# A change to a kernel

A Trainium2 kernel in raw Bass. Each change is traced through the code before it is run; then its result is given, and at the end why.

## The inputs

The reference program's inputs, by name, type and shape:

~~~text
L0_attn_x: float32 [2, 1024, 256]
L0_attn_W_key: float32 [64, 256]
L0_attn_W_value: float32 [64, 256]
L0_attn_W_output: float32 [256, 64]
L0_attn_W_shift: float32 [256, 256]
L0_attn_gate: float32 [256]
L0_attn_time_decay: float32 [64]
L0_attn_time_first: float32 [64]
L0_attn_ln_gamma: float32 [256]
L0_attn_ln_beta: float32 [256]
L0_ffn_W0: float32 [1024, 256]
L0_ffn_bias0: float32 [1024]
L0_ffn_W1: float32 [256, 1024]
L0_ffn_bias1: float32 [256]
L1_attn_Wq: float32 [256, 256]
L1_attn_bq: float32 [256]
L1_attn_Wk: float32 [256, 256]
L1_attn_bk: float32 [256]
L1_attn_Wv: float32 [256, 256]
L1_attn_bv: float32 [256]
L1_attn_Wo: float32 [256, 256]
L1_attn_bo: float32 [256]
L1_ffn_gate_w: float32 [8, 256]
L1_ffn_expert_fc1: float32 [8, 176, 256]
L1_ffn_expert_fc2: float32 [8, 176, 256]
L1_ffn_expert_proj: float32 [8, 256, 176]
L1_ffn_shared_fc1: float32 [704, 256]
L1_ffn_shared_fc2: float32 [704, 256]
L1_ffn_shared_proj: float32 [256, 704]
L1_ffn_shared_gate_w: float32 [1, 256]
~~~

## The kernel

This version passes the check below. Parts that the changes do not touch are left out, as marked.

~~~python
from contextlib import ExitStack
import math
import numpy as np
import concourse.bass as bass
from concourse import mybir
F32, F16 = mybir.dt.float32, mybir.dt.float16
ALU, ACT, AX = mybir.AluOpType, mybir.ActivationFunctionType, mybir.AxisListType
P = 128
B, T, D = 2, 1024, 256
KD = D // P
GT = 4
GW = GT * P
NG = B * T // GW
# ... lines 14 to 21 left out
H = 16
# ... lines 23 to 25 left out
QH = 4
NQ = B * H // QH
# ... lines 28 to 35 left out
WS = 2.0 ** 8
US = 2.0 ** 4
CS = 2.0 ** 8
SEL = US / (WS * CS)
# ... lines 40 to 53 left out
WCOLS = O_AO + KD * D
# ... lines 55 to 63 left out
def block_kernel(nc, x_in, w_in, small_in, rows_in, ident_in, sel_in, order_in, masks_in, alibi_in, out):
    ctx = ExitStack()
    with ctx:
        def sb(name, shape, dt):
            return ctx.enter_context(nc.sbuf_tensor(name, shape, dt))
        def sem(name):
            return ctx.enter_context(nc.semaphore(name))
# ... lines 71 to 87 left out
        xTh = sb("xTh", [P, KD, NG * GW], F16)
        xTl = sb("xTl", [P, KD, NG * GW], F16)
        n32 = sb("n32", [P, GT, D], F32)
        nh = sb("nh", [P, GT, D], F16)
        nl = sb("nl", [P, GT, D], F16)
# ... lines 93 to 97 left out
        wh = sb("wh", [P, WCOLS], F16)
        wl = sb("wl", [P, WCOLS], F16)
# ... lines 100 to 103 left out
        ident = sb("ident", [P, P], F16)
        ident32 = sb("ident32", [P, P], F32)
        sel = sb("sel", [2 * NR, MC * P], F16)
        order = sb("order", [P, NE], F32)
        hT = sb("hT", [P, FC, GW], F16)
        t16 = sb("t16", [P, 2, 2 * D], F16)
        sg = moe_part("sg", [P, 2, GW], F32)
        pr = moe_part("pr", [P, 2, GW], F32)
        u32 = moe_part("u32", [P, 2, GW], F32)
        uh = moe_part("uh", [P, 2, GW], F16)
        ul = moe_part("ul", [P, 2, GW], F16)
# ... lines 115 to 124 left out
        ch = sb("ch", [P, GT, 2 * NR], F16)
        cT = sb("cT", [2 * NR, GW], F16)
        omg = wkv_part("omg", [P, D], F32)
        gsc = wkv_part("gsc", [P, D], F32)
        R = wkv_part("R", [P, 2, GT, D], F32)
        z = wkv_part("z", [P, 2, GT, D], F32)
        zh = wkv_part("zh", [P, 2, GT, D], F16)
        zl = wkv_part("zl", [P, 2, GT, D], F16)
        zTh = wkv_part("zTh", [P, 2, KD, GW], F16)
        zTl = wkv_part("zTl", [P, 2, KD, GW], F16)
# ... lines 135 to 138 left out
        ka = wkv_part("ka", [P, GW], F32)
        eg = ka[:, 0:D]
        ev = wkv_part("ev", [P, GW], F32)
        kb = wkv_part("kb", [P, GW], F32)
        wkv = wkv_part("wkv", [P, GW], F32)
        decayw = wkv_part("decayw", [P, GW], F32)
        st32 = wkv_part("st32", [P, GW], F32)
        sth = wkv_part("sth", [P, GW], F16)
        stl = wkv_part("stl", [P, GW], F16)
        decay = sb("decay", [P, 1], F32)
        nu = sb("nu", [P, 1], F32)
        def by_chunk(v):
            return v.rearrange("p (q j c) -> p q j c", q=QC, j=QH)
        qop = [by_chunk(att_part("qop", [P, QC * QH * 512], F16)), by_chunk(xTh[:].rearrange("p k c -> p (k c)"))]
        kop = [by_chunk(att_part("kop", [P, QC * QH * 512], F16)), by_chunk(xTl[:].rearrange("p k c -> p (k c)"))]
        vals = att_part("vals", [P, B * 2 * TT * HH * VW], F32)
        vals_by = vals.rearrange("p (m t h c) -> p m t h c", m=B * 2, t=TT, h=HH)
        prob_t = att_part("prob_t", [P, 2, QH * 512], F32).rearrange("p a (j c) -> p a j c", j=QH)
        rest = prob_t.rearrange("p a j c -> p (a j c)")
# ... lines 158 to 163 stand in the diff
        vq = hT[:, 1:1 + 2 * TT * QH * VW * 2 // GW + 1, :].rearrange("p a b -> p (a b)").bitcast(F32)[
            :, 0:2 * TT * QH * VW].rearrange("p (a t r) -> p a t r", a=2, t=TT)
        mT = hT[0:MU // QC, 0, :].rearrange("p (a h c) -> p a h c", a=2, h=QC)
        masks = sb("masks", [P, 2, P], F16)
        rec = sb("rec", [P, GT, QH], F32)
        bq4 = sb("bq4", [P, KD], F32)
        low_banks = [ctx.enter_context(nc.psum_tensor(f"bank{i}", [P, 512], F32)) for i in range(2)]
        mid = ctx.enter_context(nc.psum_tensor("mid", [P, 4, 512], F32))
        bank = [low_banks[0][:], low_banks[1][:]] + [mid[:, i, :] for i in range(4)]
        ybank = ctx.enter_context(nc.psum_tensor("ybank", [P, 2, 512], F32))
        tp = bank[0].bitcast(F16).rearrange("p (k c) -> p k c", k=KD)
        order4 = order[:].unsqueeze(1).to_broadcast([P, GT, NE])
# ... lines 176 to 181 stand in the diff
        const_done = sem("const_done")
        w_in_done = [sem(f"w_in_done{i}") for i in range(RING)]
        w_high = sem("w_high")
        w_low = sem("w_low")
        set_done = sem("set_done")
        pool_set = sem("pool_set")
        x_done = sem("x_done")
        stat_done = sem("stat_done")
# ... lines 190 to 196 left out
        nl_done = sem("nl_done")
# ... lines 198 to 203 left out
        y_ready = sem("y_ready")
# ... lines 205 to 277 left out
        att_done = sem("att_done")
        ah_done = sem("ah_done")
        al_done = sem("al_done")
        ath_ready = sem("ath_ready")
        atl_ready = sem("atl_ready")
        aTh_done = sem("aTh_done")
        aTl_done = sem("aTl_done")
        ob_done = sem("ob_done")
        op_dram = nc.dram_tensor("scratch_operands", [2, B * 2, KR * HH, T], F16).ap()
        RT_STEPS = 16
        def tokens(g, t=0, n=GW):
            return bass.ds(g * GW + t * P, n)
        def tiles(g, t=0, n=GT):
            return bass.ds(g * GT + t, n)
# ... lines 292 to 295 left out
        def pe_transpose_high(pe, n):
            pe.wait_ge(nh_done, n + 1)
            for t in range(GT):
                for k in range(KD):
                    last = nc.tensor.transpose(tp[:, k, t * P:(t + 1) * P], nh[:, t, k * P:(k + 1) * P], ident[:])
            last.then_inc(th_ready, 1)
        def pe_transpose_low(pe, n, ns):
            pe.wait_ge(nl_done, ns + 1)
            pe.wait_ge(xTh_done, n + 1)
            for t in range(GT):
                for k in range(KD):
                    last = nc.tensor.transpose(tp[:, k, t * P:(t + 1) * P], nl[:, t, k * P:(k + 1) * P], ident[:])
            last.then_inc(tl_ready, 1)
        def pe_router(pe, ns, g):
            pe.wait_ge(xTl_done, ns + 1)
            for t in range(GT):
                for i, (xs, ws) in enumerate(((xTh, wh), (xTh, wl), (xTl, wh))):
                    for k in range(KD):
                        last = nc.tensor.matmul(bank[0][:, t * NR:(t + 1) * NR], xs[:, k, tokens(g, t, P)],
                                                W(ws, O_RT + k * NR, NR), start=(i == 0 and k == 0),
                                                stop=(i == 2 and k == KD - 1))
            last.then_inc(rt_ready, 1)
        def pe_transpose_routes(pe, m):
            pe.wait_ge(ch_done, m + 1)
            for t in range(GT):
                last = nc.tensor.transpose(tp[0:2 * NR, 0, t * P:(t + 1) * P], ch[:, t, :], ident[:])
            last.then_inc(ct_ready, 1)
        def pe_ffn(pe, n, f, g, steps):
            pe.wait_ge(xTh_done, n + 1)
            def hidden(c):
                for k in range(KD):
                    for i, ws in enumerate((wh, wl)):
                        last = nc.tensor.matmul(bank[2 + c % 4], W(ws, O_W0 + k * FF + c * P, P),
                                                xTh[:, k, tokens(g)], start=(k == 0 and i == 0),
                                                stop=(k == KD - 1 and i == 1))
                last.then_inc(h_ready, 1)
            def project(c):
                pe.wait_ge(gelu_done, FC * f + c + 1)
                if c == 0:
                    pe.wait_ge(x_done, n + 1)
                    pe.wait_ge(w_low, 5)
                for t in range(GT):
                    for i, ws in enumerate((wh, wl)):
                        last = nc.tensor.matmul(ybank[:, t // 2, (t % 2) * D:(t % 2 + 1) * D],
                                                hT[:, c, t * P:(t + 1) * P], W(ws, O_W1 + c * D, D),
                                                start=(c == 0 and i == 0 and t % 2 == 0),
                                                stop=(c == FC - 1 and i == 1), skip_group_check=True)
                if c == FC - 1:
                    last.then_inc(y_ready, 1)
            for c in range(FC):
# ... lines 346 to 348 left out
                for step in steps.get(c, ()):
                    step(pe)
            project(FC - 2)
            project(FC - 1)
        def pe_moe(pe, n, ns, m, g, steps):
            def hidden(c):
                rows_ = P if c < MC - 1 else ML
                for off, bk in ((O_F1, bank[2 + c % 2]), (O_F2, bank[4 + c % 2])):
                    for k in range(KD):
                        for i, (ws, xs) in enumerate(((wh, xTh), (wh, xTl), (wl, xTh))):
                            last = nc.tensor.matmul(bk[0:rows_, :], W(ws, off + k * FM + c * P, rows_),
                                                    xs[:, k, tokens(g)], start=(k == 0 and i == 0),
# ... lines 361 to 365 left out
                nc.tensor.matmul(bank[1][0:rows_, :], sel[:, c * P:c * P + rows_], cT[:],
                                 start=True, stop=True).then_inc(C_ready, 1)
            def project(c):
                rows_ = P if c < MC - 1 else ML
                pe.wait_ge(ul_done, MC * m + c + 1)
                if c == 0:
                    pe.wait_ge(x_done, n + 1)
                for t in range(GT):
                    for i, (us, ws) in enumerate(((uh, wh), (uh, wl), (ul, wh))):
                        last = nc.tensor.matmul(ybank[:, t // 2, (t % 2) * D:(t % 2 + 1) * D],
                                                us[0:rows_, c % 2, t * P:(t + 1) * P],
                                                W(ws, O_PR + c * D, D, rows_),
                                                start=(c == 0 and i == 0 and t % 2 == 0),
                                                stop=(c == MC - 1 and i == 2), skip_group_check=True)
                if c == MC - 1:
                    last.then_inc(y_ready, 1)
# ... lines 382 to 384 left out
            for c in range(MC):
# ... lines 386 to 388 left out
                for step in steps.get(c, ()):
                    step(pe)
            project(MC - 1)
        def pe_wkv(pe, b):
# ... lines 393 to 396 left out
            pe.wait_ge(x_done, n + 1)
            for j in range(2):
                for t in range(GT):
                    for i, (xs, ws) in enumerate(((xTh, wh), (xTh, wl), (xTl, wh))):
                        for k in range(KD):
                            last = nc.tensor.matmul(y_of[j][:, t // 2, (t % 2) * D:(t % 2 + 1) * D],
                                                    xs[:, k, bass.ds((2 * b + 1 - j) * GW + t * P, P)],
                                                    W(ws, O_SH + k * D, D),
                                                    start=(i == 0 and k == 0), stop=(i == 2 and k == KD - 1))
                last.then_inc(sh_ready, 1)
            for parts, banks, done, ready in ((zh, zth_bank, zh_done, zth_ready), (zl, ztl_bank, zl_done, ztl_ready)):
                for j in range(2):
# ... lines 409 to 411 left out
                    for t in range(GT):
                        for k in range(KD):
                            last = nc.tensor.transpose(banks[j][:, k, t * P:(t + 1) * P],
                                                       parts[:, j, t, k * P:(k + 1) * P], ident[:])
                    last.then_inc(ready, 1)
            for j in range(2):
                pe.wait_ge(zTh_done, q + j + 1)
                pe.wait_ge(zTl_done, q + j + 1)
                for off, bk in ((O_WK, bank[4]), (O_WV, bank[5])):
                    for k in range(KD):
                        for i, (ws, zs) in enumerate(((wh, zTh), (wh, zTl), (wl, zTh))):
                            last = nc.tensor.matmul(bk[j * NST:(j + 1) * NST, :], W(ws, off + k * NST, NST),
# ... lines 424 to 430 left out
            pe.sem_inc(pe_carrier, 1)
            nc.tensor.matmul(bank[1][NST:2 * NST, 0:1], ident32[0:NST, 0:NST], st32[0:NST, GW - 1:GW],
                             start=True, stop=True).then_inc(carry_ready, 1)
            for j in range(2):
# ... lines 435 to 437 left out
                for t in range(GT):
                    for i, (ss, ws) in enumerate(((sth, wh), (sth, wl), (stl, wh))):
                        last = nc.tensor.matmul(y_of[j][:, t // 2, (t % 2) * D:(t % 2 + 1) * D],
                                                ss[rows_, t * P:(t + 1) * P], ws[rows_, O_WO:O_WO + D],
                                                start=(i == 0), stop=(i == 2))
                last.then_inc(y_ready, 1)
# ... lines 444 to 447 left out
        def act_round(act, n):
            act.wait_ge(n32_done, n + 1)
            if not isinstance(n, int) or n:
                act.wait_ge(th_ready, n)
            nc.scalar.copy(nh[:], n32[:]).then_inc(nh_done, 1)
        def act_high_out(act, n, g):
            act.wait_ge(th_ready, n + 1)
            nc.scalar.copy(xTh[:, :, tokens(g)], tp).then_inc(xTh_done, 1)
# ... lines 456 to 458 left out
        def act_routes_out(act, m):
            act.wait_ge(ct_ready, m + 1)
            nc.scalar.copy(cT[:], tp[0:2 * NR, 0, :]).then_inc(cT_done, 1)
        def act_weights(act, r, j):
            act.wait_ge(w_in_done[j], 16 * (r + 1))
            nc.scalar.activation(wh[:, bass.ds((RING * r + j) * WCH, WCH)], stage[:, j, :], ACT.Copy,
                                 scale=WS).then_inc(w_high, 1)
        def act_ffn(act, f, steps):
            for c in range(FC):
                act.wait_ge(h_ready, FC * f + c + 1)
                nc.scalar.activation(hT[:, c, :], bank[2 + c % 4], ACT.Gelu, bias=small[:, S_B0 + c:S_B0 + c + 1],
                                     scale=1 / WS).then_inc(gelu_done, 1)
                for step in steps.get(c, ()):
                    step(act)
        def act_moe(act, m, steps):
            for c in range(MC):
                rows_ = P if c < MC - 1 else ML
                act.wait_ge(h1_ready, MC * m + c + 1)
                nc.scalar.activation(sg[0:rows_, c % 2, :], bank[2 + c % 2][0:rows_, :], ACT.Silu,
                                     scale=1 / WS).then_inc(silu_done, 1)
                act.wait_ge(u32_done, MC * m + c + 1)
                nc.scalar.copy(uh[0:rows_, c % 2, :], u32[0:rows_, c % 2, :]).then_inc(uh_done, 1)
                for step in steps.get(c, ()):
                    step(act)
        def act_wkv(act, b):
            n, q = 4 + 2 * b, 2 * b
            for j in range(2):
                act.wait_ge(zn_done, q + j + 1)
                nc.scalar.copy(zh[:, j, :, :], z[:, j, :, :]).then_inc(zh_done, 1)
            for j in range(2):
                act.wait_ge(zth_ready, q + j + 1)
                nc.scalar.copy(zTh[:, j, :, :], zth_bank[j]).then_inc(zTh_done, 1)
            act_round(act, n + 2)
            act.wait_ge(kv_ready, b + 1)
            nc.scalar.activation(ka[:], bank[4], ACT.Exp, scale=-1 / WS).then_inc(ek_done, 1)
# ... lines 494 to 496 left out
            for j in range(2):
                rows_ = slice(j * NST, (j + 1) * NST)
                act.wait_ge(st_done, q + j + 1)
                nc.scalar.copy(sth[rows_, :], st32[rows_, :]).then_inc(sth_done, 1)
                if j == 0:
                    act_round(act, n + 3)
            act_high_out(act, n + 3, (q + 3) % NG)
        def dve_normalise(dve, n, g, first=False):
            dve_moments(dve, n, g, first)
            dve_scale(dve, n, g)
        def dve_moments(dve, n, g, first=False):
            dve.wait_ge(x_done, 1 if first else n - 2)
            for t in range(GT):
                last = nc.vector.bn_stats(stat[:, t, :], x[:, tiles(g, t, 1), :])
            last.then_inc(stat_done, 1)
            dve.wait_ge(stat_done, n + 1)
            dve.sem_inc(wait_carrier, 1)
# ... lines 514 to 518 left out
        def dve_scale(dve, n, g, skipped=None):
# ... lines 520 to 524 left out
            for t in range(GT):
                last = nc.vector.tensor_scalar(n32[:, t, :], x[:, tiles(g, t, 1), :], mv[:, t, 0:1], rstd[:, t:t + 1],
                                               ALU.subtract, ALU.mult)
            last.then_inc(n32_done, 1)
        def dve_low(dve, n, ns):
            dve.wait_ge(nh_done, n + 1)
            if not isinstance(ns, int) or ns:
                dve.wait_ge(tl_ready, ns)
            nc.vector.tensor_tensor(nl[:], n32[:], nh[:], ALU.subtract).then_inc(nl_done, 1)
        def dve_low_out(dve, ns, g):
            dve.wait_ge(tl_ready, ns + 1)
            nc.vector.tensor_copy(xTl[:, :, tokens(g)], tp).then_inc(xTl_done, 1)
# ... lines 537 to 540 left out
        def dve_routes(dve, m):
            at = [0]
            def step(ins):
                at[0] += 1
                ins.then_inc(rt_step, 1)
                dve.wait_ge(rt_step, RT_STEPS * m + at[0])
# ... lines 547 to 549 left out
            step(nc.vector.tensor_scalar(lg[:], bank[0][:, 0:GT * NR].rearrange("p (t r) -> p t r", r=NR), 1 / WS,
                                         None, ALU.mult))
            step(nc.vector.tensor_reduce(mx[:], lg[:, :, 0:NE], AX.X, ALU.max))
            step(nc.vector.tensor_scalar(dl[:, :, NE:NR], lg[:, :, NE:NR], -1.0, None, ALU.mult))
            nc.vector.tensor_tensor(dl[:, :, 0:NE], lg[:, :, 0:NE], wide(mx[:]), ALU.subtract).then_inc(dl_done, 1)
            dve.wait_ge(er_done, m + 1)
            step(nc.vector.tensor_reduce(mx[:], er[:, :, 0:NE], AX.X, ALU.add))
            step(nc.vector.reciprocal(mx[:], mx[:]))
            step(nc.vector.tensor_tensor(prob[:], er[:, :, 0:NE], wide(mx[:]), ALU.mult))
            step(nc.vector.tensor_reduce(mx[:], prob[:], AX.X, ALU.max))
            step(nc.vector.tensor_tensor(s1[:], prob[:], wide(mx[:]), ALU.is_equal))
            step(nc.vector.tensor_tensor(pm[:], s1[:], order4, ALU.mult))
            step(nc.vector.tensor_reduce(mx[:], pm[:], AX.X, ALU.max))
            step(nc.vector.tensor_tensor(s1[:], pm[:], wide(mx[:]), ALU.is_equal))
            step(nc.vector.scalar_tensor_tensor(pm[:], s1[:], -2.0, prob[:], ALU.mult, ALU.add))
            step(nc.vector.tensor_reduce(mx[:], pm[:], AX.X, ALU.max))
            step(nc.vector.tensor_tensor(s2[:], pm[:], wide(mx[:]), ALU.is_equal))
            step(nc.vector.tensor_tensor(s2[:], s2[:], order4, ALU.mult))
            step(nc.vector.tensor_reduce(mx[:], s2[:], AX.X, ALU.max))
# ... lines 569 to 583 left out
            nc.vector.tensor_tensor(ch[:, :, NR:2 * NR], comb[:], ch[:, :, 0:NR], ALU.subtract).then_inc(ch_done, 1)
        def dve_weights(dve, r, j):
            dve.wait_ge(w_high, RING * r + j + 1)
            c = bass.ds((RING * r + j) * WCH, WCH)
            nc.vector.scalar_tensor_tensor(wl[:, c], stage[:, j, :], WS, wh[:, c], ALU.mult,
                                           ALU.subtract).then_inc(w_low, 1)
        def dve_ffn_sum(dve, n, f, g):
            dve.wait_ge(y_ready, n + 1)
            for h in range(2):
                nc.vector.scalar_tensor_tensor(t16[:, h, :].rearrange("p (t d) -> p t d", t=2),
                                               ybank[:, h, :].rearrange("p (t d) -> p t d", t=2), 1 / WS,
                                               row(R_B1, 2), ALU.mult, ALU.add).then_inc(t16_done, 1)
            for h in range(2):
                dve.wait_ge(t16_done, 2 * f + h + 1)
                xs = x[:, tiles(g, 2 * h, 2), :]
                last = nc.vector.scalar_tensor_tensor(xs, t16[:, h, :].rearrange("p (t d) -> p t d", t=2), 0.5, xs,
                                                      ALU.mult, ALU.add)
            last.then_inc(x_done, 1)
        def dve_sum(dve, n, g, factor, y=ybank):
            dve.wait_ge(y_ready, n + 1)
            for h in range(2):
                xs = x[:, tiles(g, 2 * h, 2), :]
                last = nc.vector.scalar_tensor_tensor(xs, y[:, h, :].rearrange("p (t d) -> p t d", t=2), factor, xs,
                                                      ALU.mult, ALU.add)
            last.then_inc(x_done, 1)
        def dve_moe(dve, m, steps):
            for c in range(MC):
# ... lines 611 to 613 left out
                nc.vector.tensor_tensor(pr[0:rows_, c % 2, :], bank[4 + c % 2][0:rows_, :], sg[0:rows_, c % 2, :],
                                        ALU.mult).then_inc(pr_done, 1)
                dve.wait_ge(pr_done, MC * m + c + 1)
                nc.vector.tensor_tensor(u32[0:rows_, c % 2, :], bank[1][0:rows_, :], pr[0:rows_, c % 2, :],
                                        ALU.mult).then_inc(u32_done, 1)
                for step in steps.get(c, ()):
                    step(dve)
        def dve_wkv(dve, b):
            n, q = 4 + 2 * b, 2 * b
            na, nb, ga, gb = n + 2, n + 3, (q + 2) % NG, (q + 3) % NG
            for j in range(2):
# ... lines 625 to 637 left out
                dve.sem_inc(wait_carrier, 1)
# ... lines 639 to 643 left out
            for j in range(2):
                for t in range(GT):
                    last = nc.vector.scalar_tensor_tensor(z[:, j, t, :], z[:, j, t, :], zmv[:, j, t, 0:1],
                                                          rows[:, R_GAM, :], ALU.subtract, ALU.mult)
# ... lines 648 to 654 left out
            for j in range(2):
                dve.wait_ge(zh_done, q + j + 1)
                nc.vector.tensor_tensor(zl[:, j, :, :], z[:, j, :, :], zh[:, j, :, :], ALU.subtract).then_inc(zl_done, 1)
# ... lines 658 to 663 left out
            dve_low(dve, na, q + 2)
# ... lines 665 to 671 left out
            nc.vector.scalar_tensor_tensor(wkv[:], bank[5], 1 / WS, ev[:], ALU.mult, ALU.mult).then_inc(wkv_done, 1)
# ... lines 673 to 677 left out
            nc.vector.tensor_tensor_scan(st32[NST:2 * NST, :], decayw[NST:2 * NST, :], wkv[NST:2 * NST, :],
                                         bank[1][NST:2 * NST, 0:1], ALU.mult, ALU.add).then_inc(st_done, 1)
            for j in range(2):
                rows_ = slice(j * NST, (j + 1) * NST)
                dve.wait_ge(sth_done, q + j + 1)
                nc.vector.tensor_tensor(stl[rows_, :], st32[rows_, :], sth[rows_, :], ALU.subtract).then_inc(stl_done, 1)
                if j == 0:
                    dve_skip(dve, nb, 1)
            dve_low(dve, nb, q + 3)
            for j in range(2):
                dve_sum(dve, n + j, 2 * b + j, 1 / WS, y_of[j])
# ... lines 689 to 692 left out
        def pool_moe(pool, m, steps):
            for c in range(MC):
                rows_ = P if c < MC - 1 else ML
                pool.wait_ge(uh_done, MC * m + c + 1)
                nc.gpsimd.tensor_tensor(ul[0:rows_, c % 2, :], u32[0:rows_, c % 2, :], uh[0:rows_, c % 2, :],
                                        ALU.subtract).then_inc(ul_done, 1)
                for step in steps.get(c, ()):
                    step(pool)
# ... lines 701 to 712 left out
        def pe_qkv(pe, n, ns, a, g):
            pe.wait_ge(xTh_done, n + 1)
            pe.wait_ge(xTl_done, ns + 1)
            for i, off in enumerate((O_AQ, O_AK)):
                for m in range(KD):
# ... lines 718 to 720 left out
                    for k in range(KD):
                        for j, (ws, xs) in enumerate(((wh, xTh), (wh, xTl), (wl, xTh))):
                            last = nc.tensor.matmul(bank[2 + o % 2], W(ws, off + k * D + m * P, P),
                                                    xs[:, k, tokens(g)], start=(k == 0 and j == 0),
# ... lines 725 to 728 left out
            for t in range(GT):
                for j, (xs, ws) in enumerate(((xTh, wh), (xTh, wl), (xTl, wh))):
                    for k in range(KD):
                        last = nc.tensor.matmul(ybank[:, t // 2, (t % 2) * D:(t % 2 + 1) * D], xs[:, k, tokens(g, t, P)],
                                                W(ws, O_AV + k * D, D), start=(j == 0 and k == 0),
                                                stop=(j == 2 and k == KD - 1))
            last.then_inc(v_ready, 1)
        def act_qkv(act, a):
            for o in range(4):
# ... lines 738 to 741 left out
                nc.scalar.activation(p32[:, o % 2, :], bank[2 + o % 2], ACT.Identity,
                                     bias=bq4[:, m:m + 1] if q else small[:, S_BK + m:S_BK + m + 1],
                                     scale=SS / math.sqrt(DH) / WS if q else 1 / WS).then_inc(p32_done, 1)
                act.wait_ge(p32_done, 4 * a + o + 1)
                act.wait_ge(scratch_done[o % 2], 48 * (2 * a + o // 2 + 1))
                nc.scalar.copy(psplit[:, o % 2, 0, :], p32[:, o % 2, :]).then_inc(ph_done, 1)
        def dve_qkv(dve, a, b, j):
            for o in range(4):
                dve.wait_ge(ph_done, 4 * a + o + 1)
                nc.vector.tensor_tensor(psplit[:, o % 2, 1, :], p32[:, o % 2, :], psplit[:, o % 2, 0, :],
                                        ALU.subtract).then_inc(pl_done, 1)
            dve.wait_ge(v_ready, a + 1)
            for t in range(GT):
                for m in range(2):
                    last = nc.vector.scalar_tensor_tensor(
                        vals_by[:, bass.ds(2 * b + m, 1), j * GT + t, :, 0:DH].rearrange("p m h c -> p (m h) c"),
                        ybank[:, t // 2, (t % 2) * D + m * P:(t % 2) * D + (m + 1) * P].rearrange(
                            "p (h c) -> p h c", h=HH), 1 / WS,
# ... lines 760 to 762 left out
        def sp_qkv(sp, a, b, j):
            for o in range(4):
                for part, done in ((0, ph_done), (1, pl_done)):
                    sp.wait_ge(done, 4 * a + o + 1 + 2 * part)
                    for place in PLACES[o // 2][part]:
                        row0 = (4 + place * DH) * HH
                        dst = op_dram[o // 2, bass.ds(2 * b + o % 2, 1), row0:row0 + P, j * GW:(j + 1) * GW]
# ... lines 770 to 783 left out
        def pe_max_block(pe, u, par, v):
            j, qt = block_of(v)
            pe.wait_ge(mx_done, MU * u + v + 1)
            dst = mid[:, 2 * (v % 2):2 * (v % 2) + 2, :]
# ... lines 788 to 792 left out
            nc.tensor.matmul(dst[:, qt // 4, (qt % 4) * P:(qt % 4 + 1) * P], ident[:], masks[:, 0, :],
                             start=False, stop=True, skip_group_check=True).then_inc(s_ready, 1)
        def dve_max_block(dve, u, v):
            qt = block_of(v)[1]
            dve.wait_ge(s_ready, MU * u + v + 1)
            flat = mid[:, 2 * (v % 2):2 * (v % 2) + 2, :].rearrange("p a b -> p (a b)")
# ... lines 799 to 805 left out
        def pe_max_end(pe, u, h):
            pe.wait_ge(mneg_done, 2 * u + h + 1)
            if h:
                pe.wait_ge(att_done, 2 * u + 1)
# ... lines 810 to 812 left out
            nc.tensor.transpose(ybank[0:HEAVY, 1, 0:P // 2].bitcast(F16), mneg[:, h, :], ident[:]).then_inc(mt_ready, 1)
        def act_max_end(act, u, par, h):
            act.wait_ge(mt_ready, 2 * u + h + 1)
            nc.scalar.copy(mT[:, par, h, :], ybank[0:HEAVY, 1, 0:P // 2].bitcast(F16)).then_inc(mT_done, 1)
# ... lines 817 to 820 left out
        def pe_scores(pe, u, par, s, j):
# ... lines 822 to 826 left out
            last = nc.tensor.matmul(bank[e % 2][:, c0:512],
# ... lines 828 to 830 left out
            if diag:
                last = nc.tensor.matmul(bank[e % 2][:, c0:c0 + P], ident[:], masks[:, 1, :], start=False, stop=True,
                                        skip_group_check=True)
            last.then_inc(st_ready, 1)
        def act_exp(act, u, s):
            c0 = span(s)
            act.wait_ge(pv_done, NS * u + s + 1)
            for j in range(QH):
                e = QH * s + j
                act.wait_ge(st_ready, QH * NS * u + e + 1)
                nc.scalar.activation(prob_t[:, s % 2, j, c0:512], bank[e % 2][:, c0:512], ACT.Exp,
                                     scale=1 / SS).then_inc(exp_done, 1)
        def pe_values(pe, u, par, s):
# ... lines 844 to 846 left out
            for j in range(QH):
                last = nc.tensor.matmul(ybank[32 * j:32 * j + VW, 0, c0:512],
# ... lines 849 to 852 left out
        def act_out(act, u, i):
            act.wait_ge(pv_done, NS * u + (HALF, NS)[i] + 2)
            nc.scalar.copy(o32, ybank[:, 0, :]).then_inc(o32_done, 1)
        def pe_out(pe, u, i):
            pe.wait_ge(o32_done, 2 * u + i + 1)
            for t in range(GT):
                last = nc.tensor.transpose(ybank[:, 1, t * P:(t + 1) * P], o32[:, t * P:(t + 1) * P], ident32[:])
            last.then_inc(ot_ready, 1)
        def dve_out(dve, u, i):
            dve.wait_ge(ot_ready, 2 * u + i + 1)
            ot = ybank[:, 1, :].rearrange("p (t j c) -> p t j c", t=GT, j=QH)
            nc.vector.reciprocal(rec[:], ot[:, :, :, DH]).then_inc(rec_done, 1)
            dve.wait_ge(rec_done, 2 * u + i + 1)
# ... lines 866 to 872 stand in the diff
                if s == HALF:
                    pe.wait_ge(m_in[par][1], 16 * (i + 1))
                for j in range(QH):
                    pe_scores(pe, u, par, s, j)
                    for v in M_SLOTS.get(QH * s + j, ()) if nxt else ():
                        if v == 0:
                            pe.wait_ge(op_in[1 - par], 48 * (i + par + 1))
                        if v == HEAVY:
                            pe.wait_ge(ql_in[1 - par], 16 * (i + par + 1))
                        pe_max_block(pe, u + 1, 1 - par, v)
                if s == 1:
                    pe_max_end(pe, u, 1)
                if s == HALF and nxt:
                    pe_max_end(pe, u + 1, 0)
                if s == HALF + 1:
                    pe.wait_ge(mT_done, 2 * u + (3 if nxt else 2))
# ... lines 889 to 900 stand in the diff
                    if nxt:
                        act_max_end(act, u + 1, 1 - par, 0)
                    act_out(act, u, 0)
            act_out(act, u, 1)
        def dve_unit(dve, u, nxt=True):
            if nxt:
                for v in range(HEAVY):
                    dve_max_block(dve, u + 1, v)
                dve_max_end(dve, u + 1, 0)
                for v in range(HEAVY, M_OUT):
                    dve_max_block(dve, u + 1, v)
            dve_out(dve, u, 0)
            if nxt:
                for v in range(M_OUT, MU):
# ... lines 915 to 938 stand in the diff
        def att_rows(b, j):
            return att[:, bass.ds(b * (H // QH) * TT, H // QH * TT), :].rearrange(
# ... lines 941 to 967 stand in the diff
            return {at + c: [step] for c, step in parts.items()}
        def merged(*lists):
            out = {}
            for steps in lists:
                for c, todo in steps.items():
                    out.setdefault(c, []).extend(todo)
            return out
        def pe_next(n, ns):
            return {3: lambda e: pe_transpose_high(e, n), 5: lambda e: pe_transpose_low(e, n, ns)}
        def act_next(n, g):
            return {1: lambda e: act_round(e, n), 3: lambda e: act_high_out(e, n, g)}
        def dve_next(n, ns, g):
            return {0: lambda e: dve_moments(e, n, g), 1: lambda e: dve_scale(e, n, g),
                    2: lambda e: dve_low(e, n, ns), 5: lambda e: dve_low_out(e, ns, g)}
# ... lines 982 to 986 left out
        def _(sp):
# ... lines 988 to 993 left out
            with sp.Fori(1, NWG) as r:
# ... lines 995 to 997 left out
            sp.wait_ge(x_done, 17)
            for c in range(2):
                sp.dma_start(op_dram[c, :, 0:4 * HH, :], alibi_in[c]).then_inc(pos_done, 16)
                sp.sem_inc(scratch_done[c], 48)
            with sp.Fori(0, B) as b:
# ... lines 1003 to 1013 left out
            with sp.Fori(0, NQ // 2 - 1) as i:
# ... lines 1015 to 1022 left out
            sp_max_row(sp, NQ - 1, 1, 0)
            sp_max_row(sp, NQ - 1, 1, 1)
            for g in range(NG):
                sp.wait_ge(x_done, 22 + g)
                sp.dma_start(out[g * GW:(g + 1) * GW, :].rearrange("(t p) d -> p t d", p=P),
# ... lines 1028 to 1030 left out
        def _(pool):
            nc.gpsimd.memset(mhalf[:], -0.5).then_inc(pool_set, 1)
            pool.wait_ge(pool_set, 1)
            with pool.Fori(0, 6) as n:
                pool_root(pool, n, ve, rstd, ve_done, rstd_done)
            with pool.Fori(0, B) as b:
# ... lines 1037 to 1041 left out
            with pool.Fori(10, 13) as n:
                pool_root(pool, n, ve, rstd, ve_done, rstd_done)
            with pool.Fori(0, NG - 1) as g:
                pool_moe(pool, g, moe_prepare(pool_next(13 + g), 1))
            pool_moe(pool, NG - 1, merged(*[moe_prepare(pool_next(16 + k), at) for k, at in enumerate(LAST_AT)]))
            pool.wait_ge(x_done, 17)
# ... lines 1048 to 1060 left out
            with pool.Fori(0, NQ // 2 - 1) as i:
# ... lines 1062 to 1065 left out
            with pool.Fori(0, NG - 1) as g:
# ... lines 1067 to 1069 left out
        def _(pe):
            pe.sem_inc(pv_done, 2)
# ... lines 1072 to 1074 left out
            with pe.Fori(0, NG - 1) as g:
# ... lines 1076 to 1082 left out
            with pe.Fori(0, B) as b:
                pe_wkv(pe, b)
            pe.wait_ge(xTl_done, SPLIT[12])
            with pe.Fori(0, 2) as g:
                pe_ffn(pe, 8 + g, 4 + g, g, {5: [lambda e: pe_transpose_high(e, 10 + g)]})
            pe_ffn(pe, 10, 6, 2, {5: [lambda e: pe_transpose_high(e, 12)],
                                  7: [lambda e: pe_transpose_low(e, 12, SPLIT[12])]})
            pe_ffn(pe, 11, 7, 3, {0: [lambda e: pe_router(e, SPLIT[12], 0)], 7: [lambda e: pe_transpose_routes(e, 0)]})
            pe.wait_ge(const_done, 4 * 16)
            def pe_moe_layer(n0, m0, last):
                s0 = SPLIT[n0]
                with pe.Fori(0, NG - 1) as g:
# ... lines 1095 to 1099 left out
            pe_moe_layer(12, 0, merged(*[moe_prepare(pe_next(16 + k, SPLIT[16] + k), at)
                                         for k, at in enumerate(LAST_AT)]))
            pe.wait_ge(xTl_done, SPLIT[16] + 3)
            pe_transpose_high(pe, 19)
            pe_transpose_low(pe, 19, SPLIT[16] + 3)
            pe.wait_ge(x_done, 17)
            with pe.Fori(0, NG) as g:
                pe_qkv(pe, 16 + g, SPLIT[16] + g, g, g)
            pe.wait_ge(v_done, NG + 1)
            pe.wait_ge(op_in[0], 48)
            pe.wait_ge(ql_in[0], 16)
            for v in range(MU):
                pe_max_block(pe, 0, 0, v)
            pe_max_end(pe, 0, 0)
            pe.wait_ge(vones_done, 1)
            with pe.Fori(0, NQ // 2 - 1) as i:
# ... lines 1116 to 1128 stand in the diff
            def load_rows(g, done):
                act.dma_start(x[:, g * GT:(g + 1) * GT, :],
                              x_in[g * GW:(g + 1) * GW, :].rearrange("(t p) d -> p t d", p=P)).then_inc(done, 16)
            load_rows(0, x0_in_done)
            act.dma_start(ident[:], ident_in).then_inc(early_done, 16)
            act.dma_start(small[:], small_in).then_inc(early_done, 16)
            for g in range(1, NG):
                load_rows(g, x_in_done)
            act.sem_inc(exp_done, 2)
            act_weights(act, 0, 0)
            act_weights(act, 0, 1)
            act_round(act, 0)
# ... lines 1141 to 1144 left out
            def act_next_weights(r):
                return {c: [lambda e, j=j: act_weights(e, r, j)] for j, c in enumerate((0, 2, 4, 6))}
            with act.Fori(0, NG - 1) as g:
                act_ffn(act, g, merged(act_next_weights(g + 1), {
                    3: [lambda e: act_round(e, g + 1)], 6: [lambda e: act_high_out(e, g + 1, g + 1)]}))
# ... lines 1150 to 1154 left out
            nc.scalar.copy(ident32[:], ident[:]).then_inc(act_set, 1)
            act_ffn(act, 3, merged(act_next_weights(4), {
                2: [lambda e: act_round(e, 4)], 4: [lambda e: act_high_out(e, 4, 0)],
                5: [lambda e: act_round(e, 5)], 7: [lambda e: act_high_out(e, 5, 1)]}))
            act.wait_ge(set_done, 4)
            with act.Fori(0, B) as b:
                act_wkv(act, b)
            with act.Fori(0, 2) as g:
                act_ffn(act, g + 4, {3: [lambda e: act_round(e, g + 10)], 6: [lambda e: act_high_out(e, g + 10, g + 2)]})
            act_ffn(act, 6, {3: [lambda e: act_round(e, 12)], 6: [lambda e: act_high_out(e, 12, 0)]})
            act_ffn(act, 7, {3: [lambda e: act_exp_routes(e, 0)], 7: [lambda e: act_routes_out(e, 0)]})
            def act_moe_layer(n0, m0, last):
                with act.Fori(0, NG - 1) as g:
# ... lines 1168 to 1171 left out
                act_moe(act, m0 + NG - 1, last)
            act_moe_layer(12, 0, merged(*[moe_prepare(act_next(16 + k, k), at) for k, at in enumerate(LAST_AT)]))
            act_round(act, 19)
            act_high_out(act, 19, 3)
            with act.Fori(0, NG) as a:
                act_qkv(act, a)
            act_max_end(act, 0, 0, 0)
            with act.Fori(0, NQ // 2 - 1) as i:
# ... lines 1180 to 1192 stand in the diff
        def _(dve):
            nc.vector.memset(decayw[:], 1.0).then_inc(set_done, 1)
            dve.sem_inc(x_done, 1)
# ... lines 1196 to 1202 stand in the diff
            for j in range(RING):
                dve_weights(dve, 0, j)
            dve.wait_ge(x_in_done, 16 * (NG - 1))
            dve.wait_ge(const_done, 4 * 16)
            with dve.Fori(0, NG - 1) as g:
                dve_moments(dve, g + 1, g + 1, first=True)
                dve_weights(dve, g + 1, 0)
                dve_scale(dve, g + 1, g + 1)
# ... lines 1211 to 1222 left out
            nc.vector.tensor_scalar(gsc[:], gsc[:], 1 / WS, None, ALU.mult).then_inc(set_done, 1)
# ... lines 1224 to 1229 left out
            dve_low(dve, 4, 0)
# ... lines 1231 to 1236 left out
            dve_low(dve, 5, 1)
            dve_ffn_sum(dve, 3, 3, 3)
            dve_low_out(dve, 1, 1)
            with dve.Fori(0, B) as b:
                dve_wkv(dve, b)
            dve.wait_ge(R_done, 6)
            with dve.Fori(0, 2) as g:
                dve_normalise(dve, g + 10, g + 2)
                dve_ffn_sum(dve, 8 + g, 4 + g, g)
            dve_normalise(dve, 12, 0)
            dve_low(dve, 12, SPLIT[12])
            dve_low_out(dve, SPLIT[12], 0)
# ... lines 1249 to 1251 left out
            def dve_moe_layer(n0, m0, last):
                s0 = SPLIT[n0]
                with dve.Fori(0, NG - 1) as g:
# ... lines 1255 to 1257 left out
                    dve_sum(dve, n0 + g, g, 0.5 / (WS * US))
                dve_moe(dve, m0 + NG - 1, last)
                dve_sum(dve, n0 + NG - 1, NG - 1, 0.5 / (WS * US))
            dve_moe_layer(12, 0, merged(*[moe_prepare(dve_next(16 + k, SPLIT[16] + k, k), at)
                                          for k, at in enumerate(LAST_AT)]))
            dve_normalise(dve, 19, 3)
            dve_low(dve, 19, SPLIT[16] + 3)
            dve_low_out(dve, SPLIT[16] + 3, 3)
            nc.vector.memset(vals.rearrange("p (r c) -> p r c", c=VW)[:, :, DH:VW], 1.0).then_inc(vones_done, 1)
            with dve.Fori(0, B) as b:
                for j in range(2):
                    dve_qkv(dve, 2 * b + j, b, j)
            for h in range(2):
                for v in range(h * HEAVY, (h + 1) * HEAVY):
                    dve_max_block(dve, 0, v)
                dve_max_end(dve, 0, h)
            with dve.Fori(0, NQ // 2 - 1) as i:
# ... lines 1275 to 1288 stand in the diff
        return w.reshape(chunks, P, -1).transpose(1, 0, 2).reshape(P, -1)
    by_dim = np.arange(D).reshape(2, HH, DH).transpose(0, 2, 1).reshape(D)
    fc1 = np.concatenate([i["L1_ffn_expert_fc1"].reshape(NE * FE, D), i["L1_ffn_shared_fc1"]], 0).T
    fc2 = np.concatenate([i["L1_ffn_expert_fc2"].reshape(NE * FE, D), i["L1_ffn_shared_fc2"]], 0).T
    proj = np.zeros((MC * P, D), np.float32)
    proj[0:NE * FE] = i["L1_ffn_expert_proj"].transpose(0, 2, 1).reshape(NE * FE, D)
    proj[NE * FE:FM] = i["L1_ffn_shared_proj"].T
    w = np.zeros((P, WCOLS), np.float32)
# ... lines 1297 to 1315 left out
    ident = np.eye(P, dtype=np.float16)
# ... lines 1317 to 1324 left out
    scaled = np.tile(slopes, B).astype(np.float64) * SS
# ... lines 1326 to 1328 left out
    alibi = np.zeros((2, 4, B * H, T), np.float16)
# ... lines 1330 to 1333 left out
    alibi = alibi.reshape(2, 4, 2 * B, HH, T).transpose(0, 2, 1, 3, 4).reshape(2, 2 * B, 4 * HH, T)
    return {"x": i["L0_attn_x"].reshape(B * T, D), "w": w, "small": small, "rows": rows, "ident": ident, "sel": sel,
            "order": order, "masks": masks, "alibi": alibi}
def kernel(**inputs):
# ... lines 1338 to 1342 left out
    out = nc.dram_tensor("out_x", (B * T, D), F32, kind="ExternalOutput").ap()
    block_kernel(nc, *args, out)
    r = run_bass_kernel_spmd(nc, [arrays], core_ids=[0])
    return r.results[0]["out_x"].reshape(B, T, D)
~~~

## The check

Each version is built for the chip and then run in the instruction-level simulator with its race detector on. The run must end, and the outputs must be finite and agree with the reference within bounds. A version can fail by a data race, a semaphore race, a deadlock, NaN or inf, wrong values, a read of memory that it has not written, or a refusal by the build. The simulator fills memory that was never written with NaN and refuses most reads of bytes that still belong to an earlier tile.

## Change 1, to the kernel above

~~~diff
--- before.py
+++ after.py
@@ -158,6 +158,7 @@
         p32 = rest[:, 0:2 * GW].rearrange("p (a c) -> p a c", a=2)
         psplit = rest[:, 2 * GW:4 * GW].bitcast(F16).rearrange("p (a h c) -> p a h c", a=2, h=2)
         att = stage_raw[:].rearrange("p (t d) -> p t d", d=QH * DH)
+        aTh, aTl = [wh[:, i * KD * GW:(i + 1) * KD * GW].rearrange("p (k c) -> p k c", k=KD) for i in range(2)]
         o32 = t16[:].rearrange("p a b -> p (a b)").bitcast(F32)
         mxs = sb("mxs", [P, MU], F32)
         mneg = sb("mneg", [P, QC, MU // QC], F16)
@@ -176,6 +177,8 @@
         zth_bank, ztl_bank = [[bank[i].bitcast(F16).rearrange("p (k c) -> p k c", k=KD) for i in pair]
                               for pair in ((1, 2), (3, 1))]
         y_of = [ybank, mid[:, 0:2, :]]
+        ath_bank, atl_bank = [bank[i].bitcast(F16).rearrange("p (k c) -> p k c", k=KD) for i in (2, 3)]
+        ya = mid[:, 2:4, :]
         x_in_done = sem("x_in_done")
         x0_in_done = sem("x0_in_done")
         early_done = sem("early_done")
@@ -866,7 +869,7 @@
             dst = att[:, bass.ds(u * TT + (QC - 1 - i) * GT, GT), :].rearrange("p t (j c) -> p t j c", j=QH)
             nc.vector.tensor_tensor(dst, ot[:, :, :, 0:DH], rec[:].unsqueeze(3).to_broadcast([P, GT, QH, DH]),
                                     ALU.mult).then_inc(att_done, 1)
-        def pe_unit(pe, u, par, i, nxt=True):
+        def pe_unit(pe, u, par, i, nxt=True, steps={}):
             pe.wait_ge(vq_done, u + 1)
             pe.wait_ge(m_in[par][0], 16 * (i + 1))
             for s in range(NS):
@@ -889,12 +892,16 @@
                     pe_out(pe, u, 0)
                 if s >= 1:
                     pe_values(pe, u, par, s - 1)
+                for step in steps.get(s, ()):
+                    step(pe)
             pe_values(pe, u, par, NS - 1)
             pe.wait_ge(att_done, 2 * u + 2)
             pe_out(pe, u, 1)
-        def act_unit(act, u, par, nxt=True):
+        def act_unit(act, u, par, nxt=True, steps={}):
             for s in range(NS):
                 act_exp(act, u, s)
+                for step in steps.get(s, ()):
+                    step(act)
                 if s == 1:
                     act_max_end(act, u, par, 1)
                 if s == HALF:
@@ -915,24 +922,30 @@
                     dve_max_block(dve, u + 1, v)
                 dve_max_end(dve, u + 1, 1)
             dve_out(dve, u, 1)
-        def pe_att_project(pe, n, a, g):
+        def pe_att_high(pe, a):
             pe.wait_ge(ah_done, a + 1)
+            if a:
+                pe.wait_ge(aTh_done, a)
             for t in range(GT):
                 for k in range(KD):
-                    last = nc.tensor.transpose(tp[:, k, t * P:(t + 1) * P], nh[:, t, k * P:(k + 1) * P], ident[:])
+                    last = nc.tensor.transpose(ath_bank[:, k, t * P:(t + 1) * P], nh[:, t, k * P:(k + 1) * P], ident[:])
             last.then_inc(ath_ready, 1)
-            pe.wait_ge(al_done, a + 2)
-            pe.wait_ge(aTh_done, a + 1)
+        def pe_att_low(pe, a):
+            pe.wait_ge(al_done, a + 1)
+            if a:
+                pe.wait_ge(aTl_done, a)
             for t in range(GT):
                 for k in range(KD):
-                    last = nc.tensor.transpose(tp[:, k, t * P:(t + 1) * P], nl[:, t, k * P:(k + 1) * P], ident[:])
+                    last = nc.tensor.transpose(atl_bank[:, k, t * P:(t + 1) * P], nl[:, t, k * P:(k + 1) * P], ident[:])
             last.then_inc(atl_ready, 1)
+        def pe_att_project(pe, a):
+            pe.wait_ge(aTh_done, a + 1)
             pe.wait_ge(aTl_done, a + 1)
-            pe.wait_ge(x_done, n + 1)
+            pe.wait_ge(x_done, 17 + a)
             for t in range(GT):
-                for j, (xs, ws) in enumerate(((xTh, wh), (xTh, wl), (xTl, wh))):
+                for j, (xs, ws) in enumerate(((aTh, wh), (aTh, wl), (aTl, wh))):
                     for k in range(KD):
-                        last = nc.tensor.matmul(ybank[:, t // 2, (t % 2) * D:(t % 2 + 1) * D], xs[:, k, tokens(g, t, P)],
+                        last = nc.tensor.matmul(ya[:, t // 2, (t % 2) * D:(t % 2 + 1) * D], xs[:, k, t * P:(t + 1) * P],
                                                 W(ws, O_AO + k * D, D), start=(j == 0 and k == 0),
                                                 stop=(j == 2 and k == KD - 1))
             last.then_inc(y_ready, 1)
@@ -941,27 +954,40 @@
                 "p (q t) c -> p t q c", t=TT)[:, j * GT:(j + 1) * GT, :, :]
         def quads(v):
             return v[:].rearrange("p t (q c) -> p t q c", c=QH * DH)
-        def act_att_project(act, a, b, j):
-            act.wait_ge(al_done, a + 1)
-            act.wait_ge(att_done, 2 * NQ + 1)
+        def act_att_high(act, a):
+            act.wait_ge(att_done, 2 * NQ // B * (a // 2 + 1) + 1)
+            if a:
+                act.wait_ge(al_done, a)
+                act.wait_ge(ath_ready, a)
             for t in range(GT):
-                last = nc.scalar.copy(quads(nh)[:, t], att_rows(b, j)[:, t])
+                last = nc.scalar.copy(quads(nh)[:, t], att_rows(a // 2, a % 2)[:, t])
             last.then_inc(ah_done, 1)
+        def act_att_out(act, a):
             act.wait_ge(ath_ready, a + 1)
-            nc.scalar.copy(xTh[:, :, tokens(2 * b + j)], tp).then_inc(aTh_done, 1)
-        def dve_att_project(dve, n, a, b, j):
+            if a:
+                act.wait_ge(y_ready, 16 + a)
+            nc.scalar.copy(aTh, ath_bank).then_inc(aTh_done, 1)
+        def dve_att_low(dve, a):
             dve.wait_ge(ah_done, a + 1)
-            nc.vector.tensor_tensor(quads(nl), att_rows(b, j), quads(nh), ALU.subtract).then_inc(al_done, 1)
+            if a:
+                dve.wait_ge(atl_ready, a)
+            nc.vector.tensor_tensor(quads(nl), att_rows(a // 2, a % 2), quads(nh), ALU.subtract).then_inc(al_done, 1)
+        def dve_att_out(dve, a):
             dve.wait_ge(atl_ready, a + 1)
-            nc.vector.tensor_copy(xTl[:, :, tokens(2 * b + j)], tp).then_inc(aTl_done, 1)
-            dve.wait_ge(y_ready, n + 1)
+            if a:
+                dve.wait_ge(y_ready, 16 + a)
+            nc.vector.tensor_copy(aTl, atl_bank).then_inc(aTl_done, 1)
+        def dve_att_sum(dve, a):
+            dve.wait_ge(y_ready, 17 + a)
+            if a:
+                dve.wait_ge(x_done, 17 + a)
             for h in range(2):
                 last = nc.vector.scalar_tensor_tensor(n32[:, 2 * h:2 * h + 2, :],
-                                                      ybank[:, h, :].rearrange("p (t d) -> p t d", t=2), 1 / WS,
+                                                      ya[:, h, :].rearrange("p (t d) -> p t d", t=2), 1 / WS,
                                                       row(R_BO, 2), ALU.mult, ALU.add)
             last.then_inc(ob_done, 1)
             dve.wait_ge(ob_done, a + 1)
-            xs = x[:, tiles(2 * b + j), :]
+            xs = x[:, tiles(a), :]
             nc.vector.tensor_tensor(xs, xs, n32[:], ALU.add).then_inc(x_done, 1)
         SPLIT = {4: 0, 8: 4, 12: 6, 16: 10, 20: 14}
         def moe_prepare(parts, at):
@@ -1116,13 +1142,19 @@
                 pe_unit(pe, 2 * i, 0, i)
                 pe_unit(pe, 2 * i + 1, 1, i)
             pe_unit(pe, NQ - 2, 0, NQ // 2 - 1)
-            pe_unit(pe, NQ - 1, 1, NQ // 2 - 1, nxt=False)
-            with pe.Fori(0, NG) as g:
-                pe_att_project(pe, 16 + g, g, g)
+            pe_unit(pe, NQ - 1, 1, NQ // 2 - 1, nxt=False, steps={
+                1: [lambda e: pe_att_high(e, 0)], 2: [lambda e: pe_att_low(e, 0)], 3: [lambda e: pe_att_project(e, 0)],
+                5: [lambda e: pe_att_high(e, 1)], 6: [lambda e: pe_att_low(e, 1)], 7: [lambda e: pe_att_project(e, 1)]})
             pe_transpose_high(pe, 20)
             pe_transpose_low(pe, 20, SPLIT[20])
             pe_router(pe, SPLIT[20], 0)
+            pe_att_high(pe, 2)
+            pe_att_low(pe, 2)
+            pe_att_project(pe, 2)
+            pe_att_high(pe, 3)
+            pe_att_low(pe, 3)
             pe_transpose_routes(pe, NG)
+            pe_att_project(pe, 3)
             pe_moe_layer(20, NG, {})
         @block.scalar
         def _(act):
@@ -1180,13 +1212,17 @@
                 act_unit(act, 2 * i, 0)
                 act_unit(act, 2 * i + 1, 1)
             act_unit(act, NQ - 2, 0)
-            act_unit(act, NQ - 1, 1, nxt=False)
-            with act.Fori(0, B) as b:
-                for j in range(2):
-                    act_att_project(act, 2 * b + j, b, j)
-            act_round(act, 20)
+            act_att_high(act, 0)
+            act_unit(act, NQ - 1, 1, nxt=False, steps={
+                1: [lambda e: act_att_out(e, 0)], 3: [lambda e: act_att_high(e, 1)], 5: [lambda e: act_att_out(e, 1)],
+                8: [lambda e: act_round(e, 20)]})
             act_high_out(act, 20, 0)
+            act.wait_ge(nl_done, SPLIT[20] + 1)
+            act_att_high(act, 2)
+            act_att_out(act, 2)
             act_exp_routes(act, NG)
+            act_att_high(act, 3)
+            act_att_out(act, 3)
             act_routes_out(act, NG)
             act_moe_layer(20, NG, {})
         @block.vector
@@ -1196,7 +1232,6 @@
             dve.sem_inc(mx_done, 2)
             dve.sem_inc(pl_done, 2)
             dve.sem_inc(v_done, 1)
-            dve.sem_inc(al_done, 1)
             dve.sem_inc(att_done, 1)
             dve.wait_ge(x0_in_done, 16)
             dve_normalise(dve, 0, 0, first=True)
@@ -1275,14 +1310,23 @@
                 dve_unit(dve, 2 * i)
                 dve_unit(dve, 2 * i + 1)
             dve_unit(dve, NQ - 2)
+            for a in range(2):
+                dve_att_low(dve, a)
+                dve_att_out(dve, a)
+                dve_att_sum(dve, a)
+            dve.wait_ge(x_done, 19)
+            dve_normalise(dve, 20, 0)
+            dve.wait_ge(atl_ready, 2)
+            dve_low(dve, 20, SPLIT[20])
             dve_unit(dve, NQ - 1, nxt=False)
-            with dve.Fori(0, B) as b:
-                for j in range(2):
-                    dve_att_project(dve, 16 + 2 * b + j, 2 * b + j, b, j)
-            dve_normalise(dve, 20, 0)
-            dve_low(dve, 20, SPLIT[20])
             dve_low_out(dve, SPLIT[20], 0)
+            dve_att_low(dve, 2)
+            dve_att_out(dve, 2)
             dve_routes(dve, NG)
+            dve_att_sum(dve, 2)
+            dve_att_low(dve, 3)
+            dve_att_out(dve, 3)
+            dve_att_sum(dve, 3)
             dve_moe_layer(20, NG, {})
 def packed(i):
     def cols(w, chunks):
~~~

### Trace

1. The hunks in order.
 - Views `aTh`, `aTl`: `wh` columns 0:1024 and 1024:2048 (KD=2, GW=512).
 - `ath_bank`, `atl_bank` = bank[2], bank[3] = mid 0, 1; `ya` = mid 2:4 = bank[4], bank[5].
 - `pe_unit`, `act_unit`: a `steps` argument.
 - The projection is split into high, low, out, project and sum pieces, using ah/al/ath/atl/aTh/aTl_done, y_ready, x_done, n32, nh, nl.
 - PE tail: groups 0, 1 inside the last unit; groups 2, 3 around router and routes.
 - ACT and DVE tails: the same interleave, and normalise 20 moved before the last DVE unit. The initial `al_done` increment is dropped.

2. Do the overlays destroy live weights? `W(ws, O_AO + k * D, D)` sits at the end, since `WCOLS = O_AO + KD * D`. Columns 0:2048 have the size of the FFN's first matrix (KD*FF = 2048 with FC=8). The offsets are in lines left out, so no clobber is shown. Earlier `wh` readers on DVE and PE precede the att_done and ath_ready/atl_ready waits that gate the copies.

3. Is batch 0 finished when `act_att_high(act, 0)` reads it? The wait is 2*8//2*1+1 = 9. One initial increment plus two per unit gives 9 after four units, which is batch 0. For a=2, 3 the wait is 17, all eight units. The counts agree.

4. Are mid banks free when PE runs `pe_att_high(pe, 0)` at s=1? The last unit has nxt=False, so no max block is issued in it. Blocks for this unit were read by DVE earlier. `pe_max_end(pe, u, 1)` at s=1 precedes the steps and waits `mneg_done, 2 * u + 2`, set after DVE consumed all blocks. Closed.

5. Does the last unit deadlock? PE s=1 needs ah_done 1, issued by ACT before its unit. PE s=2 needs al_done 1: DVE gets there after `dve_unit(dve, NQ - 2)`. PE s=3 needs aTh_done 1 (ACT step 1, ath_ready 1) and aTl_done 1 (atl_ready 1). ACT step 3 needs al_done 1 and ath_ready 1. PE s=5 needs ah_done 2 from that step. ACT step 5 needs ath_ready 2 and y_ready 17, posted at PE s=3. PE s=6 needs al_done 2, after DVE's sum 0 (y_ready 17). PE s=7 needs aTh_done 2, aTl_done 2, x_done 18. All are produced earlier.

6. Does ACT's step 8 hang? `act_round(e, 20)` waits n32_done 21, hence normalise 20, hence x_done 19 after sum 1, hence PE s=7. DVE then waits nh_done 21 in `dve_low` before reaching `dve_out`. PE needs the last unit's att_done only after its loop (`att_done, 2 * u + 2`), and `pe_out(pe, u, 0)` needs ACT's `act_out`, which follows step 8. Pool's root for n=20 is in left-out lines, and no printed line ties it to the last unit ending. No cycle is shown.

7. Do the small buffers survive? nh: `act_att_high` for a=1 waits al_done 1 and ath_ready 1. For round 20, n32_done follows DVE's reads of nh, and ACT already waited ath_ready 2. For a=2, ACT has th_ready 21 through `act_high_out` and adds `act.wait_ge(nl_done, SPLIT[20] + 1)`, which covers PE and DVE readers. nl: `dve.wait_ge(atl_ready, 2)` stands before `dve_low`, and `dve_low_out` waits tl_ready before low 2. n32: sum 1 waits x_done 18; sum 2 follows nh_done 21. Each is covered.

8. Bank reuse among groups: `pe.wait_ge(aTh_done, a)` and `aTl_done, a` guard banks 2 and 3; the y_ready 16+a waits guard aTh and aTl against the prior project. Project a waits `x_done, 17 + a`, which guards `ya` against sum a-1: 18 for a=1, 20 for a=3. These hold.

9. The tail after the unit: the router uses bank[0], which `dve_routes` reads before ch_done; routes transpose waits ch_done NG+1. DVE order low 2, out 2, routes, sum 2, low 3, out 3, sum 3 matches ACT's exp_routes between att_out 2 and high 3. PE's project 2 stands before high 3, so y_ready 19 arrives. No hang.

10. What guards `ya` after the last project? PE issues `pe_att_project(pe, 3)`, then at once `pe_moe_layer(20, NG, {})`. DVE's sum 3 waits y_ready 20 and reads `ya[:, h, :]`: bank[4] for h=0, bank[5] for h=1. Its release is x_done 21. In `pe_moe`, `hidden(0)` writes `bank[2 + c % 2]` for O_F1, then `bank[4 + c % 2]` = bank[4] for O_F2; `hidden(1)` writes bank[5].

11. Is x_done 21 awaited before that? The printed x_done wait is in `project`: `if c == 0: pe.wait_ge(x_done, n + 1)`, and it protects ybank. The first project needs ul_done from a hidden chunk, so `hidden(0)` precedes it. Formerly the projection used ybank, so that wait was enough; moving it to mid removes that cover.

12. Could another wait order it? Waits on xTh_done, xTl_done or cT_done would not do: xTl_done 15 comes before sum 3 on DVE, and cT_done comes from ACT after `act_att_out(act, 3)`, needing only ct_ready. The last DVE event PE is shown to take is aTl_done 4, posted by `dve_att_out` just before sum 3. Lines 361-365, 382-384 and 1095-1099 are left out; only an x_done 21 wait there would help, and it would make the wait in `project` redundant.

13. Time alone separates the two: six O_F1 matmuls against DVE's first read. That is not an order. The Trainium skill's PSUM page says a TensorE write and a VectorE access in one bank and quadrant must be semaphore-guarded, as the hardware neither arbitrates nor stalls. Bank[2] and bank[3] are safe through aTh_done 4 and aTl_done 4; banks 4 and 5 are not.

14. The counts, overlays and interleave hold on the printed lines. The open accesses are the MoE's first O_F2 writes to bank[4] and bank[5] against DVE's sum of group 3. The forecast is a data race there; the remaining doubt is the left-out waits.

Verdict before the run: it fails with a data race (chance of passing: 27 in 100).

### Result

The version failed with a data race.

~~~text
PsumBankConflict: PSUM bank conflict (core 0): DVE READ(mid) and the earlier PE WRITE(mid) both use PSUM bank 4, partitions 0-31, and nothing orders them: the earlier instruction is PE instruction #5262 and engine DVE is only synchronized with PE instructions through #5250.
Prior Instruction I-5122 :  PE Matmult out=[dt.float32@mid_set+1024:[[2048, 128], [1, 512]]] in=[dt.float16@xTh_set:R[PE_tmp_5110][[4096, 128], [1, 512]], dt.float16@wl_set+11488:[[20000, 128], [1, 128]]] start_tensor_calc=False stop_tensor_calc=True tile_size=(128, 128) tile_position=(0, 0) 
Current Instruction I-9789 : DVE TensorScalarPtr wait:S[x_done]>=20 out=[dt.float32@n32_set:[[1024, 128], [1, 512]]] in=[dt.float32@mid_set+1024:[[2048, 128], [1, 512]], 0.00390625, dt.float32@rows_set+1280:[[1536, 128], [0, 2], [1, 256]]] op0=AluOpType.mult reverse0=False op1=AluOpType.add reverse1=False apply_transpose=False is_tensor_scalar_addr=False is_scalar_tensor_tensor=True is_tensor_tensor_scan=False negate_second_output=False 
~~~

## Trying a fix

Steps 10, 11 and 13 already found this. The DVE read of `mid` into n32 at `x_done` 20 is sum 3, and the PE write at `mid_set+1024` is MoE's first O_F2 work in bank 4. A repair can put `x_done` 21 ahead of the MoE layer.

~~~diff
--- before.py
+++ after.py
@@ -1156,4 +1156,5 @@
             pe_transpose_routes(pe, NG)
             pe_att_project(pe, 3)
+            pe.wait_ge(x_done, 21)
             pe_moe_layer(20, NG, {})
         @block.scalar
~~~

`x_done` reaches 21 only with the last add of sum 3, which waited `ob_done` 4, so both reads of `ya` have ended and banks 4 and 5 are covered together. From PE, sum 3 needs only `y_ready` 20, posted before the new wait, and DVE reaches it before its own MoE layer, so no cycle arises. The remaining risk is a fault in left-out lines, such as a weight under `aTh` or `aTl`, that the race hid. Chance of passing: 83 in 100.

The patched version passed the check.

The run confirms that `pe.wait_ge(x_done, 21)` cures the reported race and ends without deadlock; the patched version was not run on a chip. The wait covers bank[4] and bank[5] together. It is somewhat wider than the hazard: it also holds back the O_F1 matmuls into bank[2], and it waits for the add into `x`, where `ob_done` 4 would release `ya`. That gives up an overlap; the interleave stays.

## Why change 1 failed

The rule that decides the case is in the message (same bank and partitions, unordered) and in the Trainium skill's PSUM page. By that page a chip is harmed when the two accesses overlap: collisions are not arbitrated, status 1004 follows and colliding reads mostly return wrong data. An earlier PE write would also replace the projection. Before the change the projection sat in `ybank`, which the MoE writes only in `project`, behind its `x_done` wait.

The trace in hindsight. The forecast was right, and by the real cause. Steps 10 and 11 decided it. Step 13's six O_F1 matmuls, with six O_F2 ones after them, fit the gap of 12 between #5250 and #5262, likely the projection's last matmul and the sixth O_F2 one. One word of step 12 is too strong: not only an x_done 21 wait would help, since ob_done 4, posted by the last read of `ya`, would also order the pair if PE awaited it.

Step 12 left open whether lines left out hold an x_done 21 wait; the message shows nothing there orders this pair. Step 2 rested on an unprinted FC of 8 and unprinted offsets, and step 6 on an unprinted HALF and Pool code. The patched version keeps the overlay and the interleave and passes, so the check's objections there are settled. The bank[5] read was not reported, but likely shared the fault.

To carry over. When an accumulator moves to another PSUM bank, find the accesses to the new bank by other work before and after it, and check that those made by a different engine in the same partition quadrants are ordered against the accumulator's writes and reads, directly or through other waits. A wait that guarded the old bank may come too late in the next stage.
